# A change to a kernel

A Trainium2 kernel in raw Bass. Each change is traced through the code before it is run; then its result is given, and at the end why.

## The inputs

From the reference program:

~~~python
kernel_name = 'mk_gnn_resnorm_d1_gnn_r32_07c37c'
_drawn_inputs = setup_inputs
def setup_inputs(seed: int=0):
    np.random.seed(seed)
    _w = jnp.asarray
    def _rec_inputs():
        import jax
        import jax.numpy as jnp
        _gk = jax.random.key(seed)
        x = -0.000202 + 1 * jax.random.normal(jax.random.fold_in(_gk, 1), (50000, 128), jnp.float32)
        src = jax.random.randint(jax.random.fold_in(_gk, 2), (25000,), 0, 50000, jnp.int32)
        dst = jnp.minimum((50000 * jax.random.uniform(jax.random.fold_in(_gk, 3), (25000,)) ** 2.0).astype(jnp.int32), 49999)
        _o = jnp.argsort(dst, stable=True)
        src = src[_o]
        dst = dst[_o]
        return (x, src, dst)
    x, src, dst = _rec_inputs()
    def _L0_gnn_setup():
        import jax, jax.numpy as jnp
        import numpy as np
        N, E, D, H = (50000, 25000, 128, 4)
        DH = D // H
        BN_EPS = 1e-05
        key = jax.random.key(seed)
        ks = jax.random.split(key, 16)
        s = 0.02
        inp = {'x': jax.random.normal(ks[0], (N, D), dtype=jnp.float32), 'edge_index': jax.random.randint(ks[1], (2, E), 0, N, dtype=jnp.int64), 'Wk': jax.random.normal(ks[2], (D, D), dtype=jnp.float32) * s, 'bk': jnp.zeros((D,), jnp.float32), 'Wm': jax.random.normal(ks[3], (D, D), dtype=jnp.float32) * s, 'bm': jnp.zeros((D,), jnp.float32), 'Wq': jax.random.normal(ks[4], (D, D), dtype=jnp.float32) * s, 'bq': jnp.zeros((D,), jnp.float32), 'W1': jax.random.normal(ks[5], (D, D), dtype=jnp.float32) * s, 'b1': jnp.zeros((D,), jnp.float32), 'gamma': jnp.ones((D,), jnp.float32), 'beta': jnp.zeros((D,), jnp.float32), 'W2': jax.random.normal(ks[6], (D, D), dtype=jnp.float32) * s, 'b2': jnp.zeros((D,), jnp.float32)}
        return inp
    _L0_gnn_all = _L0_gnn_setup()
    _L0_gnn_in = {k: v for k, v in _L0_gnn_all.items() if k in ('Wk', 'bk', 'Wm', 'bm', 'Wq', 'bq', 'W1', 'b1', 'gamma', 'beta', 'W2', 'b2')}
    del _L0_gnn_all
    return {'x': x, 'src': src, 'dst': dst, 'L0_gnn_Wk': _L0_gnn_in['Wk'], 'L0_gnn_bk': _L0_gnn_in['bk'], 'L0_gnn_Wm': _L0_gnn_in['Wm'], 'L0_gnn_bm': _L0_gnn_in['bm'], 'L0_gnn_Wq': _L0_gnn_in['Wq'], 'L0_gnn_bq': _L0_gnn_in['bq'], 'L0_gnn_W1': _L0_gnn_in['W1'], 'L0_gnn_b1': _L0_gnn_in['b1'], 'L0_gnn_gamma': _L0_gnn_in['gamma'], 'L0_gnn_beta': _L0_gnn_in['beta'], 'L0_gnn_W2': _L0_gnn_in['W2'], 'L0_gnn_b2': _L0_gnn_in['b2']}
def setup_inputs(seed=0):
    import zlib
    import numpy as np
    out = dict(_drawn_inputs(seed))
    spreads = {'L0_gnn_bk': (0.0, 0.8),
     'L0_gnn_bm': (0.0, 0.1),
     'L0_gnn_bq': (0.0, 0.8),
     'L0_gnn_b1': (0.0, 0.8),
     'L0_gnn_gamma': (1.0, 0.547),
     'L0_gnn_beta': (0.0, 0.503),
     'L0_gnn_b2': (0.0, 0.1)}
    factors = {'L0_gnn_Wk': 8.0, 'L0_gnn_Wq': 8.0}
    for name, (base, spread) in spreads.items():
        noise = np.random.default_rng([zlib.crc32(name.encode()), seed]).standard_normal(out[name].shape)
        drawn = base * np.exp(spread * noise) if base else spread * noise
        out[name] = jnp.asarray(drawn.astype(out[name].dtype))
    for name, factor in factors.items():
        out[name] = (out[name] * factor).astype(out[name].dtype)
    return out
~~~

## The kernel

This version passes the check below. Parts that the changes do not touch are left out, as marked.

~~~python
import math
from contextlib import ExitStack
import concourse.bass as bass
from concourse import mybir
F32 = mybir.dt.float32
BF16 = mybir.dt.bfloat16
I32 = mybir.dt.int32
U16 = mybir.dt.uint16
ALU = mybir.AluOpType
ACT = mybir.ActivationFunctionType
AX = mybir.AxisListType
N = 50000
E = 25000
D = 128
H = 4
DH = D // H
EPS = 1e-5
P = 128
TILES = -(-E // P)
U = 7
GROUPS = TILES // U
PAIRS = GROUPS // 2
QUADS = GROUPS // 4
GW = U * P
ROWS = TILES * P
SORT = 256
SR = TILES // 2
LP = E // SORT
# ... lines 29 to 35 left out
FEW = 12
ROOM = 9984
LOW = -1.0e30
SKIP = 100000
HALF = N // 2
assert CHUNKS == GROUPS
def build(nc, x, src, dst, Wk, bk, Wm, bm, Wq, bq, W1, b1, gamma, beta, W2, b2, y, DEBUG=None):
    ctx = ExitStack()
    with ctx:
        def sb(name, shape, dt=F32):
            return ctx.enter_context(nc.sbuf_tensor(name, shape, dt))
        def sem(name):
            return ctx.enter_context(nc.semaphore(name))
        xdst_d = nc.dram_tensor("xdst_d", [GROUPS, P, GW], F32).ap()
        scores_d = nc.dram_tensor("scores_d", [ROWS, H], F32).ap()
        alpha_d = nc.dram_tensor("alpha_d", [ROWS, H], F32).ap()
        same_d = nc.dram_tensor("same_d", [P * SORT], BF16).ap()
        ident = sb("ident", [P, P])
        down = sb("down", [P, P])
        up = sb("up", [P, P])
# ... lines 56 to 65 left out
        big = sb("big", [P, ROWS])
        dst_i = sb("dst_i", [P, TILES + U], I32)
        src_i = sb("src_i", [P, TILES + U], I32)
        out_i = sb("out_i", [P, TILES + U], I32)
        row_i = sb("row_i", [P, TILES + U], I32)
        stage = sb("stage", [P, 4, U], I32)
        rows = sb("rows", [P, 2, GW])
        ringA = sb("ringA", [P, 2, GW])
        ringB = sb("ringB", [P, 2, GW])
        zring = sb("zring", [P, 4, GW])
        flags = sb("flags", [P, 4, GW + 2], BF16)
        small = sb("small", [P, 2, U * H])
        sc = sb("sc", [P, TILES * H])
        gs = sb("gs", [P, H * TILES])
        sums = sb("sums", [P, 2, GROUPS])
        bn = sb("bn", [P, 12])
        rest = sb("rest", [P, D])
        many_i = sb("many_i", [1, 1], I32)
# ... lines 84 to 88 left out
        def take(n):
            used[0] += n
            assert used[0] <= ROOM
            return room[:, used[0] - n:used[0]]
        va, vb, t1, t2 = (take(SORT) for _ in range(4))
        key, pay, key1 = (take(SORT) for _ in range(3))
        same1 = take(SORT + 1)
        same2 = take(SORT + 1)
        seqno = take(SORT).bitcast(I32)
        same16 = take(SORT // 2).bitcast(BF16)
        raw = take(2 * SORT).bitcast(I32)
        one_i = take(2).bitcast(I32)
        seg = take((H + 1) * SORT)
# ... lines 102 to 107 stand in the diff
        carry = take(8)
        xin = [room[:, i * CW:(i + 1) * CW] for i in range(4)]
        final_rows = [rows[:, 0], rows[:, 1], ringB[:, 0], ringB[:, 1]]
        bound = sc[:, 0:TILES]
        ends = sc[:, TILES:2 * TILES]
        counted = sc[:, 2 * TILES:2 * TILES + 1]
        shared = sc[:, 2 * TILES + 1:2 * TILES + 2]
        PS = [ctx.enter_context(nc.psum_tensor(f"ps{i}", [P, 1024], F32)) for i in range(4)]
# ... lines 116 to 124 left out
        marks = sem("marks")
# ... lines 126 to 133 left out
        k_kept = sem("k_kept")
# ... lines 135 to 141 left out
        s_made = sem("s_made")
        s_kept = sem("s_kept")
        scores_out = sem("scores_out")
        g_in = [sem(f"g_in{h}") for h in range(2)]
        g_kept = sem("g_kept")
        soft_pe = sem("soft_pe")
# ... lines 148 to 153 stand in the diff
        a_out = [sem(f"a_out{h}") for h in range(2)]
        a_all = sem("a_all")
        a_in = sem("a_in")
        f_in = [sem(f"f_in{h}") for h in range(4)]
        o_made = sem("o_made")
        o_turned = sem("o_turned")
# ... lines 160 to 173 left out
        late_ready = sem("late_ready")
# ... lines 175 to 180 left out
        def hold(eng, name, s, value):
            if isinstance(value, int):
                if value > 0:
                    eng.wait_ge(s, value)
            else:
                eng.wait_ge(s, value)
                eng.sem_inc(pace[name], 1)
        class Steps:
            def __init__(self, eng, name, s):
                self.eng, self.name, self.sem, self.n, self.local = eng, name, s, 0, 0
            def __call__(self, ins):
                ins.then_inc(self.sem, 1)
                self.local += 1
            def skip(self, n):
                self.settle()
                self.eng.sem_inc(self.sem, n)
                self.local += n
            def until(self, local):
                hold(self.eng, self.name, self.sem, self.n + local)
            def settle(self):
                hold(self.eng, self.name, self.sem, self.n + self.local)
            def loop(self, eng, first, last, body):
                self.n, self.local = self.n + self.local, 0
# ... lines 204 to 206 left out
                once = self.local
                self.local = 0
                with eng.Fori(first + 1, last) as i:
# ... lines 210 to 212 left out
                    assert self.local == once, (self.local, once)
                self.n, self.local = start + (last - first) * once, 0
        def group(t, g):
            return t[:, bass.ds(g * GW, GW)]
        block = ctx.enter_context(nc.Block())
        @block.sync
        def _(sp):
            sp.wait_ge(raw_clear, 1)
            for a, edges_ in ((0, dst), (SORT, src)):
                sp.dma_start(raw[0:LP, a:a + SORT],
                             edges_[0:LP * SORT].rearrange("(p n) -> p n", p=LP)).then_inc(lists_in, 16)
                sp.dma_start(raw[LP:LP + 1, a:a + E - LP * SORT],
                             edges_[LP * SORT:E].rearrange("(p n) -> p n", p=1)).then_inc(lists_in, 16)
# ... lines 226 to 232 left out
            sp.dma_start(alpha_d.rearrange("(p t) h -> p (t h)", p=P), gs[:, :]).then_inc(ones_out, 16)
# ... lines 234 to 243 left out
            sp.wait_ge(s_kept, GROUPS)
# ... lines 245 to 248 left out
            def load_marks(i):
                for h in range(4):
                    g = 4 * i + h
                    hold(sp, "sp", h_kept, g - 3)
                    sp.dma_start(flags[:, h, 0:GW + 1],
                                 same_d[bass.ds(g * GW, GW + 1)].partition_broadcast(P)).then_inc(f_in[h], 16)
# ... lines 255 to 257 left out
            sp.wait_ge(late_ready, 1)
            late = sp.value_load(late_i[0:1, 0:1], min_val=0, max_val=ROWS)
            sp.wait_ge(weights_ready, 1)
# ... lines 261 to 263 left out
            def store(c, k):
                hold(sp, "sp", d_done, c + 1)
                hold(sp, "sp", d_part, c + 1)
                if isinstance(c, int) and c == CHUNKS - 1:
                    sp.wait_ge(d_out[(c - 1) % 4], 16 * QUADS)
                sp.dma_start(nodes(y, c), xin[k]).then_inc(d_out[k], 16)
            def turns(i, dense, edge):
                for h in range(4):
                    s = 4 * i + h
                    if edge:
                        hold(sp, "sp", e_made, s - 3)
                        sp.dma_start(zring[:, h, :],
                                     xdst_d[bass.ds(s, 1), :, :].rearrange("o p n -> (o p) n")).then_inc(e_in[h], 16)
# ... lines 277 to 294 left out
            for h in range(4):
                sp.wait_ge(d_out[h], 16 * QUADS)
                sp.wait_ge(e_out[h], 16 * U * QUADS)
        @block.gpsimd
        def _(pool):
# ... lines 300 to 333 left out
            pool.sem_inc(consts, 1)
# ... lines 335 to 344 left out
            def gather(table, index, out, width, done, free, quads=QUADS):
                def issue(g, h, i, at):
                    r = h % 2
                    for k in range(U):
                        pool.indirect_dma_start(out=out[:, r, k * width:(k + 1) * width], out_offset=None, in_=table,
                                                in_offset=at(k)).then_inc(done[r], 16)
# ... lines 351 to 353 left out
            pool.wait_ge(kd_turned, GROUPS)
            gather(x[:, :], src_i, rows, D, qs_in, lambda g, h, i: hold(pool, "pool", qs_turned, g - 1))
            pool.wait_ge(qs_turned, GROUPS)
            pool.wait_ge(late_ready, 1)
            late = pool.value_load(late_i[0:1, 0:1], min_val=0, max_val=ROWS)
            many = pool.value_load(many_i[0:1, 0:1], min_val=0, max_val=E)
            pool.wait_ge(indexed, 2)
            pool.wait_ge(scores_out, 16)
            def softmax(quads):
                gather(scores_d[:, :], row_i, small, H, g_in, lambda g, h, i: hold(pool, "pool", g_kept, g - 1), quads)
                pool.wait_ge(ones_out, 16)
                pool.wait_ge(weights_ready, 1)
                pool.wait_ge(g_kept, 4 * quads)
                def weights(g, h, i):
                    hold(pool, "pool", a_out[h % 2], (2 * i + h // 2) * 16 * U)
                    step(pool.tensor_copy(small[:, h % 2, :], gs[:, bass.ds(g * U * H, U * H)]))
                def scatter_weights(g, h, i, at):
                    step.settle()
                    for k in range(U):
                        pool.indirect_dma_start(out=alpha_d[:, :], out_offset=at(k),
                                                in_=small[:, h % 2, k * H:(k + 1) * H],
                                                in_offset=None).then_inc(a_out[h % 2], 16)
                stream(row_i, weights, scatter_weights, quads)
                for h in range(2):
                    pool.wait_ge(a_out[h], 16 * U * 2 * quads)
                pool.sem_inc(a_all, 1)
            before = step.n, step.local
            with pool.If(many > FEW * GW):
                softmax(QUADS)
            all_steps = step.n + step.local
            step.n, step.local = before
            with pool.Else():
                softmax(FEW // 4)
                step.skip(all_steps - step.n - step.local)
            def weigh(i):
                for h in range(2):
                    g = 2 * i + h
                    hold(pool, "pool", o_turned, g - 1)
                    pool.tensor_tensor(ringA[:, h, :].rearrange("p (n d) -> p n d", d=DH),
                                       group(big, g).rearrange("p (n d) -> p n d", d=DH),
                                       sc[:, bass.ds(g * U * H, U * H)].unsqueeze(2).to_broadcast([P, U * H, DH]),
                                       ALU.mult).then_inc(o_made, 1)
            pool.wait_ge(a_in, 16)
            pool.wait_ge(m_kept, GROUPS)
            weigh(0)
            with pool.Fori(1, PAIRS) as i:
# ... lines 400 to 402 left out
            def scatter(g, h, at):
                hold(pool, "pool", e_done, g + 1)
                for k in range(U):
                    pool.indirect_dma_start(out=y[:, :], out_offset=at(k), in_=final_rows[h][:, k * D:(k + 1) * D],
                                            in_offset=None, bounds_check=N - 1, oob_is_err=False).then_inc(e_out[h], 16)
            def scatter_stored(g, h, i, at):
                hold(pool, "pool", d_out[h], (i + 1) * 16)
                scatter(g, h, at)
            before = step.n, step.local
            with pool.If(late > 0):
                for h in range(4):
                    pool.wait_ge(d_out[h], 16 * QUADS)
                stream(out_i, reused, lambda g, h, i, at: scatter(g, h, at))
            step.n, step.local = before
            with pool.Else():
                stream(out_i, reused, scatter_stored)
        @block.scalar
        def _(act):
            step = Steps(act, "act", act_step)
            act.wait_ge(biases_in, 16 * 8)
            def keys(i):
                for h in range(2):
# ... lines 425 to 427 left out
                    act.activation(ringA[:, h, :], PS[0][:, 0:GW], ACT.Identity).then_inc(kx_ready, 1)
# ... lines 429 to 432 left out
                    act.activation(group(big, g), PS[1][:, 0:GW], ACT.Identity, bias=bkc[:, 0:1]).then_inc(k_kept, 1)
            keys(0)
            with act.Fori(1, PAIRS) as i:
                keys(i)
            act.wait_ge(k_made, GROUPS)
            def scores(i):
                for h in range(2):
                    g = 2 * i + h
                    hold(act, "act", qs_turned, g + 1)
                    hold(act, "act", m_made, g - 1)
                    act.activation(ringA[:, h, :], PS[0][:, 0:GW], ACT.Identity).then_inc(qx_ready, 1)
            scores(0)
            with act.Fori(1, PAIRS) as i:
# ... lines 446 to 453 stand in the diff
                    g = 2 * i + h
                    hold(act, "act", h_kept, g + 1)
                    step.settle()
                    step(act.activation(rows[:, h, :], group(big, g), ACT.Square,
                                        accum_out=sums[:, 1, bass.ds(g, 1)]))
                    act.sem_inc(pace["act"], 1)
            step.loop(act, 0, PAIRS, square)
            step.settle()
            act.sem_inc(squares, 1)
# ... lines 463 to 503 left out
            def work(dense, edge):
                turns(0, dense, edge)
                with act.Fori(1, QUADS) as i:
                    turns(i, dense, edge)
                for s in range(GROUPS, GROUPS + 3):
                    after(s, s % 4, s // 4, dense, edge, s < GROUPS + 2, True)
            act.wait_ge(h_made, GROUPS)
            with act.If(late > 0):
                work(True, False)
                work(False, True)
            with act.Else():
                work(True, True)
        @block.vector
        def _(dve):
# ... lines 518 to 600 left out
            def mark(same, n, only=None):
                dve.sem_inc(sorted_keys, 1)
# ... lines 603 to 609 left out
                dve.sem_inc(marks, 1)
# ... lines 611 to 616 left out
            dve.sem_inc(raw_clear, 1)
            dve.sem_inc(ones_made, 1)
# ... lines 619 to 627 left out
            dve.sem_inc(order_pe, 1)
# ... lines 629 to 634 left out
            dve.sem_inc(order_pe, 1)
# ... lines 636 to 638 left out
            falls = dve.value_load(one_i[0:1, 0:1], min_val=0, max_val=E)
            before = step.local
            with dve.If(falls > 0):
                lo, hi = va.bitcast(U16)[:, 0::2], va.bitcast(U16)[:, 1::2]
                high(key, t1, t2, hi)
                step(dve.tensor_copy(lo, pay))
                v = sort(va, vb)
                unpack(v)
            with dve.Else():
                dve.sem_inc(dve_step, step.local - before)
            mark(same1, 0)
            step(dve.tensor_copy(same16, same1[:, 0:SORT]))
            step(dve.scalar_tensor_tensor(t2, same1[:, 1:SORT + 1], float(SKIP), key, ALU.mult, ALU.add))
            step.settle()
            dve.sem_inc(marks, 1)
            dve.wait_ge(turned, 1)
            for m, (dest, top) in enumerate(((dst_i, N - 1.0), (src_i, N - 1.0), (out_i, 2.0 * SKIP))):
                psv = PS[m][:, 0:2 * P].rearrange("p (c t) -> p c t", c=2)[:, :, 0:SR]
                step(dve.tensor_scalar(dest[:, 0:TILES].rearrange("p (t c) -> p c t", c=2), psv, top, None, ALU.min))
            step.settle()
            dve.sem_inc(indexed, 1)
            step(dve.tensor_copy(bound, bound.bitcast(I32)))
            step(dve.tensor_copy(ends, dst_i[:, 0:TILES]))
# ... lines 662 to 664 left out
            step(dve.tensor_reduce(counted, ends[:, 0:TILES - U], AX.X, ALU.add))
            step.settle()
            dve.sem_inc(late_pe, 1)
            step(dve.tensor_copy(t1, place[:, :].bitcast(I32)))
            step.settle()
            step(dve.tensor_copy(key, pay))
            step(dve.tensor_scalar(t2[:, 0:1], sign_i[:, 0:1], float(SR), None, ALU.is_ge))
            step.settle()
            step(dve.tensor_scalar(t2[:, 0:1], t2[:, 0:1], float(ROWS), None, ALU.mult))
# ... lines 674 to 677 left out
            step(dve.tensor_scalar(lo, t1, t2[:, 0:1], None, ALU.add))
# ... lines 679 to 684 left out
            mark(same2, 1, t2)
            step(dve.tensor_tensor(t1, same2[:, 0:SORT], same2[:, 1:SORT + 1], ALU.max))
            step(dve.tensor_copy(key, seqno))
            step.settle()
            step(dve.tensor_reduce(shared, t1, AX.X, ALU.add))
            step.settle()
            step(dve.tensor_scalar(t1, t1, -float(E), float(E), ALU.mult, ALU.add))
            step.settle()
            dve.sem_inc(late_pe, 1)
            step(dve.tensor_tensor(key, key, t1, ALU.add))
            step(dve.tensor_scalar(pay, pay, 32767.0, None, ALU.min))
# ... lines 696 to 699 left out
            step(dve.scalar_tensor_tensor(lo, same2[:, 0:SORT], 32768.0, pay, ALU.mult, ALU.add))
# ... lines 701 to 703 left out
            step(dve.tensor_copy(pay, w.bitcast(U16)[:, 0::2]))
            step.settle()
            step(dve.tensor_scalar(same2[:, 0:SORT], pay, 32768.0, None, ALU.is_ge))
            step.settle()
            step(dve.scalar_tensor_tensor(pay, same2[:, 0:SORT], -32768.0, pay, ALU.mult, ALU.add))
            step.settle()
            dve.sem_inc(marks, 1)
            dve.wait_ge(shifted, 5)
            step(dve.tensor_copy(same2[:, SORT:SORT + 1], PS[2][:, 2:3]))
            step.settle()
            dve.sem_inc(marks, 1)
            dve.wait_ge(late_dve, 2)
            step(dve.tensor_copy(late_i[0:1, 0:1], PS[3][0:1, 0:1]))
            step(dve.tensor_copy(many_i[0:1, 0:1], PS[3][0:1, 1:2]))
            step.settle()
            dve.sem_inc(late_ready, 1)
# ... lines 720 to 729 stand in the diff
                    hold(dve, "dve", q_made, g + 1)
                    hold(dve, "dve", s_made, g - 1)
                    dve.scalar_tensor_tensor(ringB[:, h, :], PS[1][:, 0:GW], bqc[:, 0:1], group(big, g),
                                             ALU.add, ALU.mult).then_inc(qk_ready, 1)
                    hold(dve, "dve", m_made, g + 1)
                    hold(dve, "dve", qk_ready, g + 1)
                    dve.tensor_tensor(group(big, g).rearrange("p (n d) -> p n d", d=D),
                                      PS[2][:, 0:GW].rearrange("p (n d) -> p n d", d=D),
                                      bmr[:, :].unsqueeze(1).to_broadcast([P, U, D]), ALU.add).then_inc(m_kept, 1)
                    hold(dve, "dve", s_made, g + 1)
                    dve.tensor_copy(sc[:, bass.ds(g * U * H, U * H)], PS[3][:, 0:U * H]).then_inc(s_kept, 1)
            dve.wait_ge(k_kept, GROUPS)
            for h in range(2):
                dve.wait_ge(kd_saved[h], 16 * PAIRS)
            dve.wait_ge(biases_in, 16 * 8)
# ... lines 745 to 854 stand in the diff
                hold(dve, "dve", h_made, g - 1)
                hold(dve, "dve", run_sums, g)
                first = isinstance(g, int) and g == 0
                r = h % 2
                dve.tensor_tensor_scan(ringB[:, r, :], flags[:, h, 0:GW], PS[2 * r][:, 0:GW],
                                       0.0 if first else ringB[:, 1 - r, GW - 1:GW],
                                       ALU.mult, ALU.add).then_inc(run_sums, 1)
            def keep(g, h):
                hold(dve, "dve", h_made, g + 1)
                dve.scalar_tensor_tensor(group(big, g), flags[:, h, 1:GW + 1], 0.0, PS[2 * (h % 2) + 1][:, 0:GW],
                                         ALU.is_equal, ALU.mult,
                                         accum_out=sums[:, 0, bass.ds(g, 1)]).then_inc(h_kept, 1)
# ... lines 867 to 874 left out
            with dve.Fori(1, QUADS) as i:
                run_group(i)
            scan(GROUPS - 1, 3, QUADS)
            keep(GROUPS - 2, 2)
            keep(GROUPS - 1, 3)
            dve.wait_ge(squares, 1)
            dve.wait_ge(h_kept, GROUPS)
            step(dve.tensor_reduce(bn[:, 0:2], sums[:, :, :], AX.X, ALU.add))
            step.settle()
            step(dve.tensor_scalar(bn[:, 0:2], bn[:, 0:2], 1.0 / N, None, ALU.mult))
            step.settle()
            step(dve.tensor_tensor(bn[:, 4:5], bn[:, 0:1], bn[:, 0:1], ALU.mult))
            step(dve.tensor_tensor(bn[:, 6:7], bn[:, 0:1], b1c[:, 0:1], ALU.add))
            step.settle()
            step(dve.tensor_tensor(bn[:, 2:3], bn[:, 1:2], bn[:, 4:5], ALU.subtract))
            step.settle()
            dve.sem_inc(bn_var, 1)
            dve.wait_ge(bn_sd, 1)
            step(dve.reciprocal(bn[:, 4:5], bn[:, 3:4]))
            step(dve.tensor_tensor(bn[:, 6:7], b1c[:, 0:1], bn[:, 6:7], ALU.subtract))
            step.settle()
            step(dve.tensor_tensor(bn[:, 5:6], bn[:, 4:5], gammac[:, 0:1], ALU.mult))
            step.settle()
            step(dve.scalar_tensor_tensor(bn[:, 7:8], bn[:, 6:7], bn[:, 5:6], betac[:, 0:1], ALU.mult, ALU.add))
            step.settle()
            dve.sem_inc(bn_bias, 1)
            dve.wait_ge(rest_made, 1)
            step(dve.tensor_tensor(rest[:, :], PS[2][:, 0:D], b2r[:, :], ALU.add))
            step.settle()
            dve.sem_inc(rest_ready, 1)
# ... lines 905 to 907 left out
            def halves(n, k):
                st = lnst[:, k, 0:6 * n].rearrange("p (n s) -> p n s", s=6)
                q = lnsm[:, k, :, 0:n]
                step(dve.tensor_tensor(q[:, 0, :], st[:, :, 1], st[:, :, 4], ALU.add))
                step(dve.tensor_tensor(q[:, 1, :], st[:, :, 1], st[:, :, 4], ALU.subtract))
                step(dve.tensor_tensor(q[:, 2, :], st[:, :, 2], st[:, :, 5], ALU.add))
            def square(n, k):
                q = lnsm[:, k, :, 0:n]
                step(dve.tensor_tensor(q[:, 1, :], q[:, 1, :], q[:, 1, :], ALU.mult))
            def variance(n, k, var):
                q = lnsm[:, k, :, 0:n]
                dve.scalar_tensor_tensor(q[:, 3, :], q[:, 1, :], D / 4.0, q[:, 2, :],
                                         ALU.mult, ALU.add).then_inc(var, 1)
            def inverse(n, k, sd, count, done, used):
# ... lines 922 to 924 left out
                step(dve.reciprocal(q[:, 5, :], q[:, 4, :]))
            def offset(n, k, scale):
                q = lnsm[:, k, :, 0:n]
                dve.scalar_tensor_tensor(q[:, 6, :], q[:, 0, :], -0.5, q[:, 5, :],
                                         ALU.mult, ALU.mult).then_inc(scale, 1)
            def share(c, k):
                hold(dve, "dve", d_scale, c + 1)
                for j in range(CA, CN):
                    row = xin[k][:, j * D:(j + 1) * D]
                    ins = dve.tensor_scalar(row, row, lnsm[:, k, 5, j:j + 1], lnsm[:, k, 6, j:j + 1],
                                            ALU.mult, ALU.add)
# ... lines 936 to 938 left out
            def turn_of(s, h, i, dense, edge):
# ... lines 940 to 942 left out
                def small(there, n, body, after=None):
# ... lines 944 to 952 left out
                def at():
# ... lines 954 to 1014 left out
            def work(dense, edge):
# ... lines 1016 to 1018 left out
                step.loop(dve, 0, QUADS, turns)
                step.settle()
                last = 3
                if edge:
                    inverse(U, 4 + last, e_sd, GROUPS, e_done, GROUPS - 4)
                if dense:
                    halves(CN, last)
                    step.settle()
                    square(CN, last)
                    step.settle()
                    variance(CN, last, d_var)
                if edge:
                    step.settle()
                    offset(U, 4 + last, e_scale)
                if dense:
                    inverse(CN, last, d_sd, CHUNKS, d_done, CHUNKS - 4)
                    step.settle()
                    offset(CN, last, d_scale)
                    share(CHUNKS - 1, last)
                step.settle()
            before = step.n, step.local
            with dve.If(late > 0):
                work(True, False)
                work(False, True)
            step.n, step.local = before
            with dve.Else():
                work(True, True)
        @block.tensor
        def _(pe):
            pe.wait_ge(consts, 1)
            def wide(out, w, data):
                pe.matmul(out[:, 0:512], w[:, :], data[:, 0:512], start=True, stop=True)
                return pe.matmul(out[:, 512:GW], w[:, :], data[:, 512:GW], start=True, stop=True)
            def flip(out, data):
                for k in range(U):
                    last = pe.transpose(out[:, k * P:(k + 1) * P], data[:, k * P:(k + 1) * P], ident[:, :])
                return last
            def borders(n):
# ... lines 1057 to 1059 left out
                pe.wait_ge(marks, 2 * n + 1)
                pe.matmul(PS[2 * n][:, 2:3], up[:, :], (same1, same2)[n][:, 0:1], start=True, stop=True)\
                  .then_inc(shifted, 1)
            def by_tiles(arrays):
                for m, t in enumerate(arrays):
                    for c in range(2):
                        last = pe.transpose(PS[m][:, c * P:(c + 1) * P], t[:, c * P:(c + 1) * P], ident[:, :])
                last.then_inc(turned, 1)
# ... lines 1068 to 1070 left out
            pe.matmul(PS[0][0:1, 4:5], pack[:, 0:1], signs[:, 4:5], start=True, stop=True).then_inc(order_dve, 1)
            borders(0)
            pe.wait_ge(marks, 2)
            by_tiles((key, pay, t2))
            pe.wait_ge(indexed, 1)
            pe.wait_ge(weights_in, 16 * 5)
            def keys(i):
                for h in range(2):
# ... lines 1079 to 1083 left out
                    hold(pe, "pe", k_kept, g)
                    wide(PS[1], wk, ringA[:, h, :]).then_inc(k_made, 1)
            keys(0)
            with pe.Fori(1, PAIRS // 2) as i:
                keys(i)
            borders(1)
            with pe.Fori(PAIRS // 2, PAIRS) as i:
                keys(i)
            pe.wait_ge(late_pe, 1)
            pe.matmul(PS[3][0:1, 0:1], counted, signs[:, 4:5], start=True, stop=True).then_inc(late_dve, 1)
            pe.wait_ge(late_pe, 2)
            pe.matmul(PS[3][0:1, 1:2], shared, signs[:, 4:5], start=True, stop=True).then_inc(late_dve, 1)
            pe.wait_ge(marks, 4)
# ... lines 1097 to 1104 stand in the diff
                flip(PS[0], rows[:, h, :]).then_inc(qs_turned, 1)
            def scores(i):
                for h in range(2):
                    g = 2 * i + h
                    hold(pe, "pe", qx_ready, g + 1)
                    hold(pe, "pe", qk_ready, g)
                    wide(PS[1], wq, ringA[:, h, :]).then_inc(q_made, 1)
                    hold(pe, "pe", m_kept, g)
                    for k in range(U):
                        last = pe.matmul(PS[2][:, k * D:(k + 1) * D], ringA[:, h, k * P:(k + 1) * P], wm[:, :],
                                         start=True, stop=True)
                    last.then_inc(m_made, 1)
                    if not isinstance(g, int) or g < GROUPS - 1:
# ... lines 1118 to 1120 left out
                    for k in range(U):
                        last = pe.matmul(PS[3][:, k * H:(k + 1) * H], ringB[:, h, k * P:(k + 1) * P], heads[:, :],
                                         start=True, stop=True)
                    last.then_inc(s_made, 1)
            flip_rows(0, 0, 1)
            scores(0)
# ... lines 1127 to 1160 stand in the diff
                flip(PS[2 * h], ringA[:, h, :]).then_inc(o_turned, 1)
            def first_layer(g, h):
                hold(pe, "pe", run_sums, g + 1)
                hold(pe, "pe", h_kept, g - 1)
                wide(PS[2 * h + 1], w1, ringB[:, h, :]).then_inc(h_made, 1)
            flip_sums(0, 0)
            flip_sums(1, 1)
            first_layer(0, 0)
            with pe.Fori(1, PAIRS) as i:
# ... lines 1170 to 1173 left out
            first_layer(GROUPS - 1, 1)
            pe.wait_ge(bn_rest, 1)
            pe.matmul(PS[2][:, 0:D], bn[:, 8:9].to_broadcast([P, P]), w2[:, :], start=True, stop=True)\
              .then_inc(rest_made, 1)
            def edges(i):
                for h in range(4):
# ... lines 1180 to 1183 left out
                    for k in range(U):
                        out = PS[h][:, k * D:(k + 1) * D]
                        pe.matmul(out, ringA[:, h % 2, k * P:(k + 1) * P], w2[:, :], start=True, stop=False)
                        last = pe.matmul(out, zring[:, h, k * P:(k + 1) * P], ident[:, :], start=False, stop=True)
                    last.then_inc(e_made, 1)
            pe.wait_ge(rest_ready, 1)
            edges(0)
            with pe.Fori(1, QUADS) as i:
# ... lines 1192 to 1207 left out
~~~

## The check

Each version is built for the chip and then run in the instruction-level simulator with its race detector on. The run must end, and the outputs must be finite and agree with the reference within bounds. A version can fail by a data race, a semaphore race, a deadlock, NaN or inf, wrong values, a read of memory that it has not written, or a refusal by the build. The simulator fills memory that was never written with NaN and refuses most reads of bytes that still belong to an earlier tile.

## Change 1, to the kernel above

~~~diff
--- before.py
+++ after.py
@@ -102,6 +102,8 @@
         fwd = take((H + 1) * SORT)
         bwd = take((H + 1) * SORT)
         negs = take(SORT)
+        same_t = take(TILES)
+        same_n = take(P + 1)
         pack = take(12)
         crow = take(2 * P)
         cscan = take(P + 2)
@@ -148,6 +150,7 @@
         soft_dve = sem("soft_dve")
         soft_act = sem("soft_act")
         soft_exp = sem("soft_exp")
+        narrowed = sem("narrowed")
         scores_taken = sem("scores_taken")
         weights_ready = sem("weights_ready")
         ones_made, ones_out = sem("ones_made"), sem("ones_out")
@@ -446,8 +449,12 @@
                 scores(i)
             act.wait_ge(late_ready, 1)
             late = act.value_load(late_i[0:1, 0:1], min_val=0, max_val=ROWS)
+            many = act.value_load(many_i[0:1, 0:1], min_val=0, max_val=E)
             act.wait_ge(soft_act, 1)
-            act.activation(seg[0:SR, 0:H * SORT], bwd[0:SR, 0:H * SORT], ACT.Exp).then_inc(soft_exp, 1)
+            with act.If(many > FEW * GW):
+                act.activation(seg[0:SR, 0:H * SORT], bwd[0:SR, 0:H * SORT], ACT.Exp).then_inc(soft_exp, 1)
+            with act.Else():
+                act.activation(seg[0:FEW * U, 0:H * P], bwd[0:FEW * U, 0:H * P], ACT.Exp).then_inc(soft_exp, 1)
             step(act.activation(bn[:, 9:10], epsc[:, 0:1], ACT.Sqrt))
             def square(i):
                 for h in range(2):
@@ -720,10 +727,18 @@
             late = dve.value_load(late_i[0:1, 0:1], min_val=0, max_val=ROWS)
             many = dve.value_load(many_i[0:1, 0:1], min_val=0, max_val=E)
             dve.wait_ge(turned, 2)
-            psv = PS[0][:, 0:2 * P].rearrange("p (c t) -> p c t", c=2)[:, :, 0:SR]
-            step(dve.tensor_scalar(row_i[:, 0:TILES].rearrange("p (t c) -> p c t", c=2), psv, ROWS - 1.0, None, ALU.min))
+            for m, to in enumerate((row_i[:, 0:TILES], same_t)):
+                psv = PS[m][:, 0:2 * P].rearrange("p (c t) -> p c t", c=2)[:, :, 0:SR]
+                step(dve.tensor_scalar(to.rearrange("p (t c) -> p c t", c=2), psv, ROWS - 1.0, None, ALU.min))
             step.settle()
             dve.sem_inc(indexed, 1)
+            dve.wait_ge(narrowed, 1)
+            step(dve.tensor_copy(same_n[0:FEW * U, 0:P], PS[2][0:FEW * U, 0:P]))
+            step.settle()
+            dve.sem_inc(marks, 1)
+            dve.wait_ge(narrowed, 2)
+            dve.tensor_copy(same_n[0:FEW * U, P:P + 1], PS[2][0:FEW * U, P:P + 1]).then_inc(marks, 1)
+            dve.wait_ge(marks, 7)
             def scores(i):
                 for h in range(2):
                     g = 2 * i + h
@@ -745,110 +760,117 @@
             scores(0)
             with dve.Fori(1, PAIRS) as i:
                 scores(i)
-            sp_, sn_ = same2[0:SR, 0:SORT], same2[0:SR, 1:SORT + 1]
-            K = H + 1
-            segv = seg[0:SR, :].rearrange("p (j f) -> p j f", j=K)
-            fwdv = fwd[0:SR, :].rearrange("p (j f) -> p j f", j=K)
-            bwdv = bwd[0:SR, :].rearrange("p (j f) -> p j f", j=K)
-            ng = negs[0:SR, :]
-            whole_before, whole_low, whole_after = (pack[0:SR, j:j + 1] for j in (9, 10, 11))
-            turn_no = [0]
-            def cross(a, b, back, last, whole, start, op0, op1):
-                n = b - a
-                step.settle()
-                step(dve.tensor_copy(pack[0:SR, 0:n].unsqueeze(2), last))
-                step(dve.tensor_copy(pack[0:SR, H:H + n], whole.to_broadcast([SR, n])))
-                step(dve.memset(cscan[0:n, SR:SR + 1] if back else cscan[0:n, 0:1], start))
+            def softmax(R, W, same, quads):
+                sp_, sn_ = same[0:R, 0:W], same[0:R, 1:W + 1]
+                K = H + 1
+                segv = seg[0:R, 0:K * W].rearrange("p (j f) -> p j f", j=K)
+                fwdv = fwd[0:R, 0:K * W].rearrange("p (j f) -> p j f", j=K)
+                bwdv = bwd[0:R, 0:K * W].rearrange("p (j f) -> p j f", j=K)
+                ng = negs[0:R, 0:W]
+                whole_before, whole_low, whole_after = (pack[0:R, j:j + 1] for j in (9, 10, 11))
+                turn_no = [0]
+                def cross(a, b, back, last, whole, start, op0, op1):
+                    n = b - a
+                    step.settle()
+                    step(dve.tensor_copy(pack[0:R, 0:n].unsqueeze(2), last))
+                    step(dve.tensor_copy(pack[0:R, H:H + n], whole.to_broadcast([R, n])))
+                    step(dve.memset(cscan[0:n, R:R + 1] if back else cscan[0:n, 0:1], start))
+                    step.settle()
+                    dve.sem_inc(soft_pe, 1)
+                    turn_no[0] += 1
+                    dve.wait_ge(soft_dve, turn_no[0])
+                    step(dve.tensor_copy(crow[0:n, :].rearrange("p (a n) -> p a n", a=2)[:, :, 0:R],
+                                         PS[3][0:n, 0:2 * P].rearrange("p (a n) -> p a n", a=2)[:, :, 0:R]))
+                    step.settle()
+                    m, v = crow[0:n, P:P + R], crow[0:n, 0:R]
+                    if back:
+                        step(dve.tensor_tensor_scan(cscan[0:n, 0:R][:, ::-1], m[:, ::-1], v[:, ::-1], start, op0, op1))
+                    else:
+                        step(dve.tensor_tensor_scan(cscan[0:n, 1:R + 1], m, v, start, op0, op1))
+                    step.settle()
+                    dve.sem_inc(soft_pe, 1)
+                    turn_no[0] += 1
+                    dve.wait_ge(soft_dve, turn_no[0])
+                    step(dve.tensor_copy(carry[0:R, 0:n], PS[3][0:R, 512:512 + n]))
+                    step.settle()
+                def forward(a, b, mask, start, op0, op1, whole):
+                    step.settle()
+                    for j in range(a, b):
+                        step(dve.tensor_tensor_scan(fwdv[:, j, :], mask, segv[:, j, :], start, op0, op1))
+                    cross(a, b, False, fwdv[:, a:b, W - 1:W], whole, start, op0, op1)
+                    for j in range(a, b):
+                        step(dve.tensor_tensor_scan(fwdv[:, j, :], mask, segv[:, j, :], carry[0:R, j - a:j - a + 1],
+                                                    op0, op1))
+                    step.settle()
+                def backward(a, b):
+                    for j in range(a, b):
+                        step(dve.scalar_tensor_tensor(fwdv[:, j, :], sn_, 0.0, fwdv[:, j, :], ALU.is_equal, ALU.mult))
+                    step.settle()
+                    for j in range(a, b):
+                        step(dve.tensor_tensor_scan(bwdv[:, j, ::-1], sn_[:, ::-1], fwdv[:, j, ::-1], 0.0,
+                                                    ALU.mult, ALU.add))
+                    cross(a, b, True, bwdv[:, a:b, 0:1], whole_after, 0.0, ALU.mult, ALU.add)
+                    for j in range(a, b):
+                        step(dve.tensor_tensor_scan(bwdv[:, j, ::-1], sn_[:, ::-1], fwdv[:, j, ::-1],
+                                                    carry[0:R, j - a:j - a + 1], ALU.mult, ALU.add))
+                    step.settle()
+                step(dve.tensor_scalar(ng, sp_, 1.0, -LOW, ALU.subtract, ALU.mult))
+                step(dve.memset(segv[:, H, :], 1.0))
+                step(dve.tensor_reduce(whole_before, sp_, AX.X, ALU.min))
+                step(dve.tensor_reduce(whole_after, sn_, AX.X, ALU.min))
+                step.settle()
+                step(dve.tensor_scalar(whole_low, whole_before, 1.0, -LOW, ALU.subtract, ALU.mult))
+                forward(H, K, sp_, 0.0, ALU.mult, ALU.add, whole_before)
+                backward(H, K)
+                def take_scores(i):
+                    for h in range(2):
+                        g = 2 * i + h
+                        hold(dve, "dve", g_in[h], (i + 1) * 16 * U)
+                        dve.tensor_copy(gs[:, :].rearrange("p (h t) -> p h t", h=H)[:, :, bass.ds(g * U, U)],
+                                        small[:, h, :].rearrange("p (t h) -> p h t", h=H)).then_inc(g_kept, 1)
+                def take_all(pairs):
+                    take_scores(0)
+                    with dve.Fori(1, pairs) as i:
+                        take_scores(i)
+                    dve.wait_ge(g_kept, 2 * pairs)
+                    dve.sem_inc(scores_taken, 1)
+                step.settle()
+                dve.wait_ge(ones_out, 16)
+                take_all(4 * quads // 2)
+                turn_no[0] += 1
+                dve.wait_ge(soft_dve, turn_no[0])
+                step(dve.tensor_copy(seg[0:R, 0:H * W], PS[0][0:R, 0:H * W]))
+                forward(0, H, ng, LOW, ALU.add, ALU.max, whole_low)
+                backward(0, H)
+                step(dve.tensor_tensor(bwd[0:R, 0:H * W], seg[0:R, 0:H * W], bwd[0:R, 0:H * W], ALU.subtract))
+                step.settle()
+                dve.sem_inc(soft_act, 1)
+                dve.wait_ge(soft_exp, 1)
+                forward(0, H, sp_, 0.0, ALU.mult, ALU.add, whole_before)
+                backward(0, H)
+                for j in range(H):
+                    step(dve.reciprocal(fwdv[:, j, :], bwdv[:, j, :]))
+                    step(dve.tensor_tensor(segv[:, j, :], segv[:, j, :], bwdv[:, H, :], ALU.mult))
+                step.settle()
+                step(dve.tensor_tensor(seg[0:R, 0:H * W], seg[0:R, 0:H * W], fwd[0:R, 0:H * W], ALU.mult))
                 step.settle()
                 dve.sem_inc(soft_pe, 1)
                 turn_no[0] += 1
                 dve.wait_ge(soft_dve, turn_no[0])
-                step(dve.tensor_copy(crow[0:n, :].rearrange("p (a n) -> p a n", a=2)[:, :, 0:SR],
-                                     PS[3][0:n, 0:2 * P].rearrange("p (a n) -> p a n", a=2)[:, :, 0:SR]))
-                step.settle()
-                m, v = crow[0:n, P:P + SR], crow[0:n, 0:SR]
-                if back:
-                    step(dve.tensor_tensor_scan(cscan[0:n, 0:SR][:, ::-1], m[:, ::-1], v[:, ::-1], start, op0, op1))
-                else:
-                    step(dve.tensor_tensor_scan(cscan[0:n, 1:SR + 1], m, v, start, op0, op1))
-                step.settle()
-                dve.sem_inc(soft_pe, 1)
-                turn_no[0] += 1
-                dve.wait_ge(soft_dve, turn_no[0])
-                step(dve.tensor_copy(carry[0:SR, 0:n], PS[3][0:SR, 512:512 + n]))
-                step.settle()
-            def forward(a, b, mask, start, op0, op1, whole):
-                step.settle()
-                for j in range(a, b):
-                    step(dve.tensor_tensor_scan(fwdv[:, j, :], mask, segv[:, j, :], start, op0, op1))
-                cross(a, b, False, fwdv[:, a:b, SORT - 1:SORT], whole, start, op0, op1)
-                for j in range(a, b):
-                    step(dve.tensor_tensor_scan(fwdv[:, j, :], mask, segv[:, j, :], carry[0:SR, j - a:j - a + 1],
-                                                op0, op1))
-                step.settle()
-            def backward(a, b):
-                for j in range(a, b):
-                    step(dve.scalar_tensor_tensor(fwdv[:, j, :], sn_, 0.0, fwdv[:, j, :], ALU.is_equal, ALU.mult))
-                step.settle()
-                for j in range(a, b):
-                    step(dve.tensor_tensor_scan(bwdv[:, j, ::-1], sn_[:, ::-1], fwdv[:, j, ::-1], 0.0,
-                                                ALU.mult, ALU.add))
-                cross(a, b, True, bwdv[:, a:b, 0:1], whole_after, 0.0, ALU.mult, ALU.add)
-                for j in range(a, b):
-                    step(dve.tensor_tensor_scan(bwdv[:, j, ::-1], sn_[:, ::-1], fwdv[:, j, ::-1],
-                                                carry[0:SR, j - a:j - a + 1], ALU.mult, ALU.add))
-                step.settle()
-            step(dve.tensor_scalar(ng, sp_, 1.0, -LOW, ALU.subtract, ALU.mult))
-            step(dve.memset(segv[:, H, :], 1.0))
-            step(dve.tensor_reduce(whole_before, sp_, AX.X, ALU.min))
-            step(dve.tensor_reduce(whole_after, sn_, AX.X, ALU.min))
-            step.settle()
-            step(dve.tensor_scalar(whole_low, whole_before, 1.0, -LOW, ALU.subtract, ALU.mult))
-            forward(H, K, sp_, 0.0, ALU.mult, ALU.add, whole_before)
-            backward(H, K)
-            def take_scores(i):
-                for h in range(2):
-                    g = 2 * i + h
-                    hold(dve, "dve", g_in[h], (i + 1) * 16 * U)
-                    dve.tensor_copy(gs[:, :].rearrange("p (h t) -> p h t", h=H)[:, :, bass.ds(g * U, U)],
-                                    small[:, h, :].rearrange("p (t h) -> p h t", h=H)).then_inc(g_kept, 1)
-            def take_all(pairs):
-                take_scores(0)
-                with dve.Fori(1, pairs) as i:
-                    take_scores(i)
-                dve.wait_ge(g_kept, 2 * pairs)
-                dve.sem_inc(scores_taken, 1)
-            step.settle()
-            dve.wait_ge(ones_out, 16)
+                parts = W // P
+                for c in range(parts):
+                    step(dve.tensor_copy(gs[:, 0:R * parts * H].rearrange("p (t c h) -> p c h t", c=parts, h=H)[:, c],
+                                         PS[1][:, 512 * c:512 * c + H * P].rearrange("p (h t) -> p h t", h=H)[:, :, 0:R]))
+                step.settle()
+                dve.sem_inc(weights_ready, 1)
+            before = step.n, step.local
             with dve.If(many > FEW * GW):
-                take_all(PAIRS)
+                softmax(SR, SORT, same2, QUADS)
+            all_steps = step.n + step.local
+            step.n, step.local = before
             with dve.Else():
-                take_all(FEW // 2)
-            turn_no[0] += 1
-            dve.wait_ge(soft_dve, turn_no[0])
-            step(dve.tensor_copy(seg[0:SR, 0:H * SORT], PS[0][0:SR, 0:H * SORT]))
-            forward(0, H, ng, LOW, ALU.add, ALU.max, whole_low)
-            backward(0, H)
-            step(dve.tensor_tensor(bwd[0:SR, 0:H * SORT], seg[0:SR, 0:H * SORT], bwd[0:SR, 0:H * SORT], ALU.subtract))
-            step.settle()
-            dve.sem_inc(soft_act, 1)
-            dve.wait_ge(soft_exp, 1)
-            forward(0, H, sp_, 0.0, ALU.mult, ALU.add, whole_before)
-            backward(0, H)
-            for j in range(H):
-                step(dve.reciprocal(fwdv[:, j, :], bwdv[:, j, :]))
-                step(dve.tensor_tensor(segv[:, j, :], segv[:, j, :], bwdv[:, H, :], ALU.mult))
-            step.settle()
-            step(dve.tensor_tensor(seg[0:SR, 0:H * SORT], seg[0:SR, 0:H * SORT], fwd[0:SR, 0:H * SORT], ALU.mult))
-            step.settle()
-            dve.sem_inc(soft_pe, 1)
-            turn_no[0] += 1
-            dve.wait_ge(soft_dve, turn_no[0])
-            for c in range(2):
-                step(dve.tensor_copy(gs[:, :].rearrange("p (t c h) -> p c h t", c=2, h=H)[:, c],
-                                     PS[1][:, 512 * c:512 * c + H * P].rearrange("p (h t) -> p h t", h=H)[:, :, 0:SR]))
-            step.settle()
-            dve.sem_inc(weights_ready, 1)
+                softmax(FEW * U, P, same_n, FEW // 4)
+                step.skip(all_steps - step.n - step.local)
             def scan(g, h, i):
                 hold(dve, "dve", o_turned, g + 1)
                 hold(dve, "dve", f_in[h], i * 16)
@@ -1097,8 +1119,14 @@
             pe.matmul(PS[2][:, 2:3], up[:, :], same2[:, 0:1], start=True, stop=True).then_inc(shifted, 1)
             pe.wait_ge(marks, 5)
             pe.wait_ge(kx_ready, GROUPS)
-            by_tiles((pay,))
+            pe.wait_ge(k_kept, GROUPS)
+            by_tiles((pay, same2))
             pe.wait_ge(indexed, 2)
+            pe.transpose(PS[2][0:FEW * U, 0:P], same_t[:, 0:FEW * U], ident[:, :]).then_inc(narrowed, 1)
+            pe.wait_ge(marks, 6)
+            pe.matmul(PS[2][0:FEW * U, P:P + 1], up[0:FEW * U, 0:FEW * U], same_n[0:FEW * U, 0:1],
+                      start=True, stop=True).then_inc(narrowed, 1)
+            pe.wait_ge(marks, 7)
             def flip_rows(g, h, arrived):
                 hold(pe, "pe", qs_in[h], arrived * 16 * U)
                 hold(pe, "pe", qx_ready, g)
@@ -1127,34 +1155,44 @@
             with pe.Fori(1, PAIRS - 1) as i:
                 scores(i)
             scores(PAIRS - 1)
-            asked = [0]
-            def cross(n, back):
-                asked[0] += 1
-                pe.wait_ge(soft_pe, asked[0])
-                pe.transpose(PS[3][0:n, 0:SR], pack[0:SR, 0:n], ident[0:SR, 0:SR])
-                pe.transpose(PS[3][0:n, P:P + SR], pack[0:SR, H:H + n], ident[0:SR, 0:SR]).then_inc(soft_dve, 1)
-                asked[0] += 1
-                pe.wait_ge(soft_pe, asked[0])
-                at = 1 if back else 0
-                pe.transpose(PS[3][0:SR, 512:512 + n], cscan[0:n, at:at + SR],
-                             ident[0:n, 0:n]).then_inc(soft_dve, 1)
+            def softmax(R, W):
+                asked = [0]
+                def cross(n, back):
+                    asked[0] += 1
+                    pe.wait_ge(soft_pe, asked[0])
+                    pe.transpose(PS[3][0:n, 0:R], pack[0:R, 0:n], ident[0:R, 0:R])
+                    pe.transpose(PS[3][0:n, P:P + R], pack[0:R, H:H + n], ident[0:R, 0:R]).then_inc(soft_dve, 1)
+                    asked[0] += 1
+                    pe.wait_ge(soft_pe, asked[0])
+                    at = 1 if back else 0
+                    pe.transpose(PS[3][0:R, 512:512 + n], cscan[0:n, at:at + R],
+                                 ident[0:n, 0:n]).then_inc(soft_dve, 1)
+                cross(1, False)
+                cross(1, True)
+                pe.wait_ge(scores_taken, 1)
+                parts = W // P
+                for h in range(H):
+                    for c in range(parts):
+                        at = h * TILES
+                        last = pe.transpose(PS[0][0:R, h * W + c * P:h * W + (c + 1) * P],
+                                            gs[:, at:at + R * parts].rearrange("p (t c) -> p c t", c=parts)[:, c, :],
+                                            ident[:, :])
+                last.then_inc(soft_dve, 1)
+                for back in (False, True, False, True):
+                    cross(H, back)
+                pe.wait_ge(soft_pe, asked[0] + 1)
+                for h in range(H):
+                    for c in range(parts):
+                        last = pe.transpose(PS[1][:, 512 * c + h * P:512 * c + h * P + R],
+                                            seg[0:R, h * W + c * P:h * W + (c + 1) * P], ident[0:R, 0:R])
+                last.then_inc(soft_dve, 1)
             pe.wait_ge(s_kept, GROUPS)
-            cross(1, False)
-            cross(1, True)
-            pe.wait_ge(scores_taken, 1)
-            for h in range(H):
-                for c in range(2):
-                    last = pe.transpose(PS[0][0:SR, (2 * h + c) * P:(2 * h + c + 1) * P],
-                                        gs[:, h * TILES:(h + 1) * TILES].rearrange("p (t c) -> p c t", c=2)[:, c, :], ident[:, :])
-            last.then_inc(soft_dve, 1)
-            for back in (False, True, False, True):
-                cross(H, back)
-            pe.wait_ge(soft_pe, asked[0] + 1)
-            for h in range(H):
-                for c in range(2):
-                    last = pe.transpose(PS[1][:, 512 * c + h * P:512 * c + h * P + SR],
-                                        seg[0:SR, h * SORT + c * P:h * SORT + (c + 1) * P], ident[0:SR, 0:SR])
-            last.then_inc(soft_dve, 1)
+            pe.wait_ge(late_ready, 1)
+            many = pe.value_load(many_i[0:1, 0:1], min_val=0, max_val=E)
+            with pe.If(many > FEW * GW):
+                softmax(SR, SORT)
+            with pe.Else():
+                softmax(FEW * U, P)
             def flip_sums(g, h):
                 hold(pe, "pe", o_made, g + 1)
                 hold(pe, "pe", run_sums, g - 1)
~~~

### Trace

1. The diff, in order.
 - Scratch: `same_t` (196 floats) and `same_n` (129) are taken from `room`.
 - A new semaphore `narrowed`.
 - ScalarE: loads `many`; Exp sits in If/Else, wide [98, 1024] or narrow [84, 512].
 - VectorE: also copies PS[1] to `same_t`, fills `same_n` from PS[2], raises `marks` to 6 and 7.
 - VectorE: the softmax becomes `softmax(R, W, same, quads)` in two branches, with `step.skip`.
 - TensorE: waits `k_kept`, turns `same2` into PS[1], transposes `same_t` into PS[2], does one matmul for the border, waits `marks` 7.
 - TensorE: its softmax becomes a function in two branches on `many`.

2. Constants. TILES = 196, GROUPS = 28, PAIRS = 14, QUADS = 7, GW = 896, SR = 98, FEW·U = 84, FEW·GW = 10752 = 84·128. Scratch: the takes before `same_t` sum to 7300 floats (1024 + 768 + 514 + 256 + 128 + 512 + 2 + 3·1280 + 256). Adding 196 + 129 + 12 + 256 + 130 + 8 gives 8031, below ROOM 9984. It fits.

3. Which branch runs? `shared` counts edges equal to a neighbour in the second ordering, whose key is copied from `pay`. If that is `src`, uniform over 50000 with 25000 draws, about 25000·(1−e^−0.5) ≈ 9840 edges share, below 10752, so the narrow branch is probable. The key lines are partly left out, so both branches are traced.

4. Are PS[1] and PS[0] free when `by_tiles((pay, same2))` writes them? The last readers are ScalarE's keys: PS[0] with `.then_inc(kx_ready, 1)`, PS[1] with `.then_inc(k_kept, 1)`. TensorE waits both at 28; the second wait is the added line. `turned` rises once, on the last transpose, and matmuls complete in issue order, so `dve.wait_ge(turned, 2)` covers both banks. `same2` was fully written on 128 partitions before marks 5. The layout: `same_t[p, 2t+c] = same2[t, 128c+p]`, so column n holds positions 128n..128n+127, matching `row_i`.

5. The handshake. `indexed` 2 follows `step.settle()`, so `same_t` has landed when TensorE reads `same_t[:, 0:84]`. Output PS[2][0:84, 0:128] gives row n, position 128n+p. PS[2]'s earlier use, column 2, was copied by VectorE before marks 5. VectorE waits `narrowed` 1, copies, settles, marks 6. TensorE waits 6, multiplies `up[0:84, 0:84]` with column 0 into PS[2] column 128, `narrowed` 2. VectorE copies that column with `.then_inc(marks, 1)` and waits 7. No two engines use PS[2]'s bank at once. TensorE's wait for 7 keeps the message matmuls of `scores(0)`, which have no `m_kept` wait at g = 0, off PS[2] while column 128 is read.

6. Can a `marks` wait be met by a wrong increment? All increments come from VectorE. 1 and 2 belong to the first sort, 3 to `mark(same2, ...)`, 4 and 5 are printed, 6 needs `narrowed` 1 and 7 needs `narrowed` 2. TensorE's waits are 2, 3, 4, 5, 6, 7 in turn. Neither `narrowed` increment can overtake, since the second is behind marks 6. No ambiguity.

7. Does the cut at row 83 lose a link? The border matmul yields same[i+1, 0] for rows 0..82 and 0 for row 83, provided `up` shifts as it does in `borders`. Position 10752 would be past every shared edge when many ≤ 10752, because the sort key adds E to unshared ones. Its flag is 0 anyway, so 0 is the right value.

8. Narrow softmax by hand, R = 84, W = 128. `segv` rows lie at 0, 128, 256, 384, with the ones that are summed to counts at 512..639. Exp writes 0..511 of `seg`, and the counts are in `bwd` 512..639, so they survive it. `cross`: `pack[0:84, 0:n]` and columns 4..4+n become PS[3][0:n, 0:84] and [0:n, 128:212]; `crow` copies exactly these. Forward scan fills cscan[1:85] with start at 0; backward fills 0..83 with start at 84, read from at = 1 to 84. Every column read has been written. `carry[0:84, 0:n]` comes from PS[3] column 512, also written first.

9. Scores: `take_all(4*3//2)` = 6 pairs, groups 0..11, with g_in waits of 112 to 672, against Pool's 3 quads: 6 gathers of 7 DMAs per half, 6·112 = 672. Then gs[:, 196h : 196h+84] goes to PS[0][0:84, 128h..]; those tiles were all written. Wide gives 14 pairs, the former PAIRS.

10. Weights: seg[0:84, 128h..] goes to PS[1][:, 128h : 128h+84], and VectorE reads [128, 4, 84] into gs columns 0..335 as (t, h). Pool's last group, 11, reads 308..335. The final `soft_dve` completes after all TensorE reads of `gs`, and `ones_out` was waited, so the overwrite is ordered. `weights_ready` follows a settle.

11. Semaphore totals across branches. `cross` runs 2 + 4 times, 2 increments each way, so `soft_pe` reaches 12, then 13. `soft_dve`: 4 after the count crosses, 5 after the scores, 13 after four more crosses, 14 at the end. VectorE's `turn_no` matches at each wait, and both lists restart at 0 in each branch. `scores_taken`, `soft_act` and `soft_exp` rise once.

12. Does VectorE's step count agree after the branches? The narrow branch issues one final copy fewer (parts 1 against 2). The saved pair is restored before Else, and `step.skip(all_steps - ...)` adds 1 after a settle. Later settles meet the right total.

13. Does any engine branch differently? `many_i` is written and settled before `late_ready`; TensorE and ScalarE wait `late_ready` 1 before loading. All compare with FEW·GW, as Pool does. A register load on TensorE is new in the printed lines; the Trainium skill says every engine has its own sequencer and that TensorE reads SBUF, but does not speak of this load. It is the one build uncertainty.

14. Deadlock through the earlier waits? TensorE's `k_kept` 28 needs ScalarE keys fed by matmuls already issued. VectorE reaches `turned` 2 after `late_dve` 2, which TensorE supplies earlier. `marks` 7 precedes `flip_rows`, whose `rows` gather does not need it. No cycle.

15. Operand legality: the Trainium skill's PSUM page caps a matmul output at one bank. The new outputs are 128, 84, 4 and 1 fp32 columns inside a bank, partitions starting at 0, and VectorE writes only SBUF here.

16. Weighing: the riskiest access is the write of `same2` into PS[1], closed by `pe.wait_ge(k_kept, GROUPS)`; the next is PS[2] reuse, closed by `pe.wait_ge(marks, 7)`. No fault was found on any printed line, and a pass is forecast, with residual doubt in the TensorE register load and unprinted lines.

Verdict before the run: it passes the check (chance of passing: 84 in 100).

### Result

The version passed the check.

## Why change 1 passed

A near version failed with a data race:

~~~text
PsumBankConflict: PSUM bank conflict (core 0): PE WRITE(ps1) and the earlier Activation READ(ps1) both use PSUM bank 2, partitions 0-31, and nothing orders them: the earlier instruction is Activation instruction #84 and engine PE is only synchronized with Activation instructions through #82.
Prior Instruction I-3012 : ACT Activation out=[dt.float32@big_set:R[Activation_tmp_3010][[25088, 128], [1, 896]]] in=[dt.float32@ps1_set:[[1024, 128], [1, 896]], dt.float32@bkc_set:[[1, 128], [1, 1]], 1, 0] func=ActivationFunctionType.Identity  update:S[k_kept]++1
[cut]
~~~

From that version to this one:

~~~diff
--- before.py
+++ after.py
@@ -738,5 +738,6 @@
             dve.sem_inc(marks, 1)
             dve.wait_ge(narrowed, 2)
-            step(dve.tensor_copy(same_n[0:FEW * U, P:P + 1], PS[2][0:FEW * U, P:P + 1]))
+            dve.tensor_copy(same_n[0:FEW * U, P:P + 1], PS[2][0:FEW * U, P:P + 1]).then_inc(marks, 1)
+            dve.wait_ge(marks, 7)
             def scores(i):
                 for h in range(2):
@@ -1119,4 +1120,5 @@
             pe.wait_ge(marks, 5)
             pe.wait_ge(kx_ready, GROUPS)
+            pe.wait_ge(k_kept, GROUPS)
             by_tiles((pay, same2))
             pe.wait_ge(indexed, 2)
@@ -1125,4 +1127,5 @@
             pe.matmul(PS[2][0:FEW * U, P:P + 1], up[0:FEW * U, 0:FEW * U], same_n[0:FEW * U, 0:1],
                       start=True, stop=True).then_inc(narrowed, 1)
+            pe.wait_ge(marks, 7)
             def flip_rows(g, h, arrived):
                 hold(pe, "pe", qs_in[h], arrived * 16 * U)
~~~

The easiest place to break is TensorE's enlarged turn, `by_tiles((pay, same2))`. Its second array goes to `PS[1]`, which ScalarE's keys loop reads last, in `act.activation(group(big, g), PS[1][:, 0:GW], ...)`, raising `k_kept`. The older wait, `pe.wait_ge(kx_ready, GROUPS)`, covers ScalarE only through the last activation that reads `PS[0]`. TensorE's own `hold(pe, "pe", k_kept, g)` stops at 27 for the last group, so the 28th read stays open. `pe.wait_ge(k_kept, GROUPS)` closes it.

The near version lacks that line, and its message names exactly this pair: a PE write to `ps1` against the Activation read that updates `k_kept`, in bank 2, with PE synchronized only through #82 and the read being #84.

In the kernel before the change, `by_tiles((pay,))` wrote `PS[0]` alone. The next write of `PS[1]`, `wide(PS[1], wq, ...)`, waits for `qx_ready`, which ScalarE raises in a later activation.

The deciding rule is in the message (two engines on one bank and partitions need an order) and in the Trainium skill's PSUM page, where an overlap of TensorE write and ScalarE read in one bank and quadrant raises `PSUM_COLLISION`. No chip run is shown.

The trace in hindsight. The forecast was right. Step 4 decided it: it named the last readers of `PS[0]` and `PS[1]`, their separate semaphores, and the added wait at 28; step 16 rightly ranked this access as riskiest. One statement is false: step 6 says "TensorE's waits are 2, 3, 4, 5, 6, 7 in turn", but `borders(0)` first waits at 2·0 + 1 = 1, so the waits run 1 to 7; the conclusion stands. Step 3's choice of branch was an estimate resting partly on left-out lines, and step 7 rested on the unprinted contents of `up`. The result settles the doubt in step 13 about building the register load on TensorE. Which branch the inputs took is not shown.

To carry over. When a change makes an engine write one more PSUM tensor after an existing wait, check that the wait counts the last reader of that tensor's bank, not an earlier activation that read a different one.
